# A change to a kernel

A Trainium2 kernel in Tile for eight cores. Each change is traced through the code before it is run; then its result is given, and at the end why.

## The inputs

From the reference program:

~~~python
kernel_name = 'mk_xattn_ffn_d1_seqx_r2_27e98e'
~~~

The reference program's inputs, by name, type and shape, before any split over the cores:

~~~text
x: bfloat16 [1, 4096, 512]
ctx_1024: bfloat16 [1, 3202, 512]
L0_xattn_Wq: bfloat16 [512, 512]
L0_xattn_bq: bfloat16 [512]
L0_xattn_Wk: bfloat16 [512, 512]
L0_xattn_bk: bfloat16 [512]
L0_xattn_Wv: bfloat16 [512, 512]
L0_xattn_bv: bfloat16 [512]
L0_xattn_Wo: bfloat16 [512, 512]
L0_xattn_bo: bfloat16 [512]
L0_ffn_W_experts: bfloat16 [8, 512, 512]
L0_ffn_b_experts: bfloat16 [8, 512]
L0_ffn_W_router: bfloat16 [8, 512]
L0_ffn_b_router: bfloat16 [8]
~~~

## The kernel

This version passes the check below. Parts that the changes do not touch are left out, as marked.

~~~python
import numpy as np
import concourse.bass as bass
from concourse import mybir
BF = mybir.dt.bfloat16
F32 = mybir.dt.float32
AF = mybir.ActivationFunctionType
OP = mybir.AluOpType
PSUM = bass.MemoryType.PSUM
D = 512
NK = 4
H = 16
E = 32
HG = 4
S = 3202
SH = 384
REP = S - 8 * SH
NX = REP - 128
SQ = SH // 2
NB = 4
SCALE = 1.0 / float(np.sqrt(E))
EPS = 1e-5
NEXP = 8
GROUP = 3
LAG = 2
FIRST = 6
NEAR = 1
PER = 4.7
TURNS = 37
START = 2.25
DENSE = 1500
FILL = 512
SAFE = 60.0
QMAX, KMAX = 19.0, 25.0
WARM = 9
def input_shard_spec():
    return {
        "x": (None, ("core_a", "core_b", "hbm"), None),
        "L0_ffn_W_experts": (("core_a", "core_b", "hbm"), None, None),
    }
def _consts():
    ident = np.eye(128, dtype=np.float32)
    m2 = np.zeros((128, HG, H), np.float32)
    for p in range(128):
        for g in range(HG):
            m2[p, g, 4 * g + p // 32] = 1.0
    c1 = np.concatenate([ident, m2.reshape(128, 64)], axis=1)
    vm = np.zeros((32, 512), np.float32)
    for r in range(32):
        vm[r, 32 * (r // 2):32 * (r // 2) + 32] = 1.0
    return c1, vm
def kernel(tc, ins, outs):
# ... lines 52 to 55 left out
    ET = mybir.EngineType
    AX = mybir.AxisListType.X
    c1_np, vm_np = _consts()
    with tc.tile_pool(name="cst", bufs=1) as cst, \
            tc.tile_pool(name="big", bufs=1) as big, \
            tc.tile_pool(name="pp", bufs=10) as pp, \
            tc.tile_pool(name="wk", bufs=2) as wk:
        xq = big.tile([128, 4, D], BF, name="xq")
# ... lines 64 to 66 left out
        c1f = cst.tile([128, 192], BF, name="c1f")
        nc.gpsimd.dma_start(out=c1f[:], in_=nc.inline_tensor(c1_np, name="c1tab")[:])
        ident = c1f[:, 0:128]
        xo = big.tile([128, 4, D], BF, name="xo")
# ... lines 71 to 73 left out
        xe = big.tile([NX, D], BF, name="xe")
        nc.scalar.dma_start(out=xe[:], in_=ctx[0, 8 * SH + 128:S, :])
        wk_t = cst.tile([128, NK, D], BF, name="wk_t")
        nc.sync.dma_start(out=wk_t[:], in_=ins["L0_xattn_Wk"].rearrange("(k p) o -> p k o", p=128))
        bk_r = cst.tile([1, D], BF, name="bk_r")
        nc.gpsimd.dma_start(out=bk_r[:], in_=ins["L0_xattn_bk"].rearrange("(a o) -> a o", a=1))
        bq16 = cst.tile([16, 4, E], BF, name="bq16")
        nc.gpsimd.dma_start(out=bq16[:], in_=ins["L0_xattn_bq"].rearrange("(h a e) -> h a e", a=1, e=E).to_broadcast([16, 4, E]))
        wk_own = cst.tile([128, NK, 2 * E], BF, name="wk_own")
        nc.sync.dma_start(out=wk_own[:], in_=ins["L0_xattn_Wk"].rearrange("(k p) o -> p k o", p=128)[:, :, bass.ds(pid * (2 * E), 2 * E)])
        bk_own = cst.tile([1, 2 * E], BF, name="bk_own")
        nc.sync.dma_start(out=bk_own[:], in_=ins["L0_xattn_bk"][bass.ds(pid * (2 * E), 2 * E)].rearrange("(a o) -> a o", a=1))
        wq_t = cst.tile([128, NK, D], BF, name="wq_t")
        nc.sync.dma_start(out=wq_t[:], in_=ins["L0_xattn_Wq"].rearrange("(k p) o -> p k o", p=128))
        rept = cst.tile([64, 2, 4, E], BF, name="rept")
        wv_t = cst.tile([128, NK, D], BF, name="wv_t")
        nc.sync.dma_start(out=wv_t[:], in_=ins["L0_xattn_Wv"].rearrange("(k p) o -> p k o", p=128))
        bvb = cst.tile([128, D], BF, name="bvb")
        nc.gpsimd.dma_start(out=bvb[:], in_=ins["L0_xattn_bv"].rearrange("(a o) -> a o", a=1).to_broadcast([128, D]))
        wv_own = cst.tile([128, NK, 2 * E], BF, name="wv_own")
        nc.sync.dma_start(out=wv_own[:], in_=ins["L0_xattn_Wv"].rearrange("(k p) o -> p k o", p=128)[:, :, bass.ds(pid * (2 * E), 2 * E)])
        bv_own = cst.tile([128, 2 * E], BF, name="bv_own")
        nc.sync.dma_start(out=bv_own[:], in_=ins["L0_xattn_bv"][bass.ds(pid * (2 * E), 2 * E)].rearrange("(a o) -> a o", a=1).to_broadcast([128, 2 * E]))
        vmask = cst.tile([32, D], BF, name="vmask")
        nc.gpsimd.dma_start(out=vmask[:], in_=nc.inline_tensor(vm_np, name="vmtab")[:])
        wraw = big.tile([128, NK, D], BF, name="wraw")
        xb = big.tile([128, NB, D], BF, name="xb")
        wo_t = cst.tile([128, NK, D], BF, name="wo_t")
        bo_r = cst.tile([1, D], BF, name="bo_r")
        wr = cst.tile([8, D], BF, name="wr")
        br_r = cst.tile([1, NEXP], BF, name="br_r")
        be_t = cst.tile([8, D], BF, name="be_t")
        def late_loads():
            for dst, corner, src in (
                (wraw[:], wraw[0:1, 0, 0:1], ins["L0_ffn_W_experts"][0].rearrange("(t p) i -> p t i", p=128)),
                (wr[:], wr[0:1, 0:1], ins["L0_ffn_W_router"][:, :]),
                (xb[:], xb[0:1, 0, 0:1], x[0].rearrange("(t p) d -> p t d", p=128)),
                (wo_t[:], wo_t[0:1, 0, 0:1], ins["L0_xattn_Wo"].rearrange("(k p) o -> p k o", p=128)),
                (bo_r[:], bo_r[0:1, 0:1], ins["L0_xattn_bo"].rearrange("(a o) -> a o", a=1)),
                (br_r[:], br_r[0:1, 0:1], ins["L0_ffn_b_router"].rearrange("(a o) -> a o", a=1)),
                (be_t[:], be_t[0:1, 0:1], ins["L0_ffn_b_experts"][:, :]),
            ):
                nc.vector.memset(corner, 0.0)
                nc.sync.dma_start(out=dst, in_=src)
        zw = cst.tile([128, 512], BF, name="zw")
        nc.vector.memset(zw[:], 0.0)
        neghalf = cst.tile([128, 4], F32, name="neghalf")
        nc.vector.memset(neghalf[:], -0.5)
        ones32 = cst.tile([128, 32], BF, name="ones32")
        nc.vector.memset(ones32[:], 1.0)
        ones_w = cst.tile([1, SH], BF, name="ones_w")
        nc.vector.memset(ones_w[:], 1.0)
        ones_r = ones_w[:, 0:128]
        limits = cst.tile([1, 2], F32, name="limits")
        nc.vector.memset(limits[:, 0:1], QMAX ** 2)
        nc.vector.memset(limits[:, 1:2], KMAX ** 2)
        KR = [big.tile([64, 8, SQ], BF, name=f"KR{h}") for h in range(2)]
        VA = [big.tile([128, 8, 3, E], BF, name=f"VA{h}") for h in range(2)]
        QR = [big.tile([128, 8, 4, 32], BF, name=f"QR{h}") for h in range(2)]
        WA = big.tile([128, 8, NK, D], BF, name="WA")
        YA = [nc.dram_tensor(f"ya{b}", [8, 128, D], BF) for b in range(NB - 1)]
        YA += [big.tile([128, 8, D // 2], BF, name=f"YA3{h}") for h in range(2)]
        k_own = [big.tile([64, 8, SQ], BF, name=f"k_own{h}") for h in range(2)]
        v_own = [big.tile([128, 3, 8 * E], BF, name=f"v_own{h}") for h in range(2)]
        VX = big.tile([128, 2 * E], BF, name="VX")
        VE = big.tile([32, 2 * E], BF, name="VE")
        q_own = [big.tile([128, 8, 128], BF, name=f"q_own{h}") for h in range(2)]
        wt_own = big.tile([128, NK, D], BF, name="wt_own")
        cT = big.tile([128, NK, SH + REP], BF, name="cT")
        KT = big.tile([128, 2, 25 * 128], BF, name="KT")
        kbd = big.tile([128, 2, HG, 32], BF, name="kbd")
        vbd = big.tile([32, 2, D], BF, name="vbd")
        pex = big.tile([32, NB, 128], BF, name="pex")
        cex = big.tile([128, NK, 32], BF, name="cex")
        xT = big.tile([128, NK, 4, 128], BF, name="xT")
        wrT = cst.tile([128, NK, NEXP], BF, name="wrT")
        bqf = cst.tile([128, H], F32, name="bqf")
# ... lines 151 to 153 left out
        blocks = cst.tile([128, 4, 32], BF, name="blocks")
        qm = cst.tile([128, 4, 32], BF, name="qm")
        ql_max = cst.tile([128, 1], F32, name="ql_max")
        QF = [big.tile([128, 8, 4, 32], BF, name=f"QF{h}") for h in range(2)]
        far = cst.tile([128, 4], BF, name="far")
        unsafe = cst.tile([1, 32], BF, name="unsafe")
        everyone = cst.tile([1, 8, 32], BF, name="everyone")
        redo = cst.tile([1, 1], mybir.dt.int32, name="redo")
        YX = nc.dram_tensor("yx", [8, 128, NB * D], BF)
# ... lines 163 to 166 left out
        ) as cc, tc.manual_schedule(engines={ET.PE, ET.Activation, ET.DVE}):
            def share(dst, src, sem, **pat):
                inc = cc.remote_dma_broadcast_einops(dst, src, remote_sem=cc.sems[sem], **pat)
                cc.wait_inc(cc.sems[sem], inc, acquire=[dst])
            def copy(eng, dst, src):
                if eng == 0:
                    nc.scalar.activation(dst, src, AF.Copy)
                else:
                    nc.vector.tensor_copy(dst, src)
            def k_pair(hh, c, kp):
                for k in range(NK + 1):
                    for u in range(4):
                        col = (2 * (c + u // 2) + hh) * E
                        nc.tensor.matmul(
                            kp[32 * u:32 * u + 32, :],
                            lhsT=wk_t[:, k, col:col + E] if k < NK else bk_r[:, col:col + E],
                            rhs=cT[:, k, (u % 2) * SQ:(u % 2 + 1) * SQ] if k < NK else ones_w[:, 0:SQ], start=(k == 0), stop=(k == NK))
            def k_own_copy(hh, c, kp, engs):
                for d in range(2):
                    copy(engs[d], k_own[hh][:, c + d:c + 4:2, :], kp[64 * d:64 * d + 64, :, :])
            def k_replicated(hh, alloc, eng):
# ... lines 188 to 195 left out
                kex = wk.tile([128, NX], BF, name="kex")
# ... lines 197 to 202 left out
            def v_replicated(alloc):
                vp = alloc([128, 2, 2 * E])
                kinds = ((VX, 128, cT[:, :, SH:SH + 128]), (VE, 32, cex[:]))
                for j, (dst, rows, src) in enumerate(kinds):
                    for k in range(NK):
                        nc.tensor.matmul(vp[0:rows, j, :], lhsT=src[:, k, :], rhs=wv_own[:, k, :], start=(k == 0), stop=(k == NK - 1))
                for j, (dst, rows, src) in enumerate(kinds):
                    nc.vector.tensor_tensor(dst[:], vp[0:rows, j, :], bv_own[0:rows, :], OP.add)
            def q_heads(hh, c0, n, alloc):
                qp = alloc([128, n, 128])
                for c in range(c0, c0 + n):
                    h = 2 * c + hh
                    for k in range(NK):
                        for i in range(4):
                            nc.tensor.matmul(qp[32 * i:32 * i + 32, c - c0, :], lhsT=wq_t[:, k, h * E:(h + 1) * E], rhs=xT[:, k, i, :], start=(k == 0), stop=(k == NK - 1))
                bias = bqf[:].rearrange("p (c h) -> p h c", h=2)[:, hh, c0:c0 + n]
                nc.vector.tensor_tensor(q_own[hh][:, c0:c0 + n, :], qp[:], bias.unsqueeze(2).to_broadcast([128, n, 128]), OP.add)
            def v_tile(hh, t, alloc):
                vp = alloc([128, 8 * E])
                for k in range(NK):
                    nc.tensor.matmul(
                        vp[:].rearrange("p (c e) -> p c e", e=E),
                        lhsT=cT[:, k, t * 128:(t + 1) * 128],
                        rhs=wv_t[:, k, :].rearrange("p (c h e) -> p h c e", h=2, e=E)[:, hh], start=(k == 0), stop=(k == NK - 1))
                nc.vector.tensor_tensor(
                    v_own[hh][:, t, :].rearrange("p (c e) -> p c e", e=E), vp[:].rearrange("p (c e) -> p c e", e=E),
                    bvb[:].rearrange("p (c h e) -> p h c e", h=2, e=E)[:, hh], OP.add)
            def share_k(hh):
                share(KR[hh][:], k_own[hh][:], 4 * hh, rearrange="R p S f -> S p R f")
            def share_q(hh):
                share(QR[hh][:].rearrange("p r g q -> p r (g q)"), q_own[hh][:], 4 * hh + 1, rearrange="R p S f -> S p R f")
            def share_v(hh):
                share(VA[hh][:], v_own[hh][:], 4 * hh + 2, rearrange="R p t (S f) -> S p R t f")
            def query(rows, b, g, src):
                return src[b // 2][rows, 4 * (b % 2):4 * (b % 2) + 4, g, :]
            def replicate(hh, r, alloc, eng):
                kp = alloc([128, SH])
                for u in range(2):
                    nc.tensor.matmul(kp[:, u * SQ:(u + 1) * SQ], lhsT=rept[:, u].rearrange("p i e -> p (i e)"), rhs=KR[hh][:, r, :], start=True, stop=True)
                copy(eng, KT[:, hh, r * SH:(r + 1) * SH], kp[:])
            def spread_v(hh):
                nc.vector.tensor_tensor(
                    vbd[:, hh].rearrange("p (j d) -> p j d", d=E),
                    VE[:, hh * E:(hh + 1) * E].unsqueeze(1).to_broadcast([32, H, E]),
                    vmask[:].rearrange("p (j d) -> p j d", d=E), OP.mult)
            def square_keys(hh, square):
                nc.gpsimd.memset(xsq, 0.0)
                square(ksq, KR[hh][:].rearrange("p r s -> p (r s)"))
                for n, rest in ((0, KT[0:32, hh, 8 * SH:8 * SH + 128]), (128, kbd[0:32, hh, 0, :])):
                    square(xsq[:, n:n + rest.shape[1]], rest)
            def square_pool(dst, src):
                nc.gpsimd.tensor_tensor(dst, src, src, OP.mult)
            def square_act(dst, src):
                nc.scalar.activation(dst, src, AF.Square)
            def square_queries(hh):
                square_pool(qsq, QR[hh][:].rearrange("p r g q -> p (r g q)"))
            head = c1f[:, 128:132]
            def far_keys(hh, t):
                for c in range(12):
                    nc.tensor.matmul(t[:, 2 * c:2 * c + 2], lhsT=ksq[:, c * 128:(c + 1) * 128], rhs=head[0:64, 0:2], start=True, stop=True)
                for c in range(2):
                    nc.tensor.matmul(t[:, 24 + c:25 + c], lhsT=xsq[:, c * 128:(c + 1) * 128], rhs=head[0:32, 0:1], start=True, stop=True)
                nc.vector.tensor_reduce(far[:, 2 * hh + 1:2 * hh + 2], t[:, 0:26], AX, OP.max)
            def far_queries(hh, t):
                for c in range(8):
                    nc.tensor.matmul(t[:, 4 * c:4 * c + 4], lhsT=qsq[:, c * 128:(c + 1) * 128], rhs=head, start=True, stop=True)
                nc.vector.tensor_reduce(far[:, 2 * hh:2 * hh + 1], t[:, 0:32], AX, OP.max)
            def farthest(col, n, t):
                for j in range(n):
                    nc.tensor.matmul(t[:, j, :], lhsT=far[:, col + j:col + j + 1], rhs=ident, start=True, stop=True)
                sq = wk.tile([1, 2], F32, name="sq")
                nc.vector.tensor_reduce(sq[:, 0:n], t[:, 0:n, :], AX, OP.max)
                return sq
            def set_queries(hh, okb, t):
                nc.tensor.matmul(t[:], lhsT=ones_r, rhs=okb[:], start=True, stop=True)
                okc = wk.tile([128, 1], F32, name="okc")
                nc.vector.tensor_copy(okc[:], t[:])
                nc.vector.tensor_scalar(QF[hh][:], QR[hh][:], okc[:], None, OP.mult)
            def bound_test(hh, t):
                sq = farthest(2 * hh, 2, t)
                ok = wk.tile([1, 4], F32, name="ok")
                nc.vector.tensor_tensor(ok[:, 0:2], sq[:], limits[:], OP.is_le)
                nc.vector.tensor_tensor(ok[:, 2:3], sq[:, 0:1], sq[:, 1:2], OP.mult)
                nc.vector.scalar_tensor_tensor(ok[:, 3:4], ok[:, 2:3], (SAFE / SCALE) ** 2, ok[:, 0:1], OP.is_le, OP.mult)
                okb = wk.tile([1, 1], BF, name="okb")
                nc.vector.tensor_tensor(okb[:], ok[:, 3:4], ok[:, 1:2], OP.mult)
                nc.vector.tensor_scalar(unsafe[:, hh:hh + 1], okb[:], -1.0, 1.0, OP.mult, OP.add)
                return okb
            with tc.tile_pool(name="ps0", bufs=1, space=PSUM) as ps0:
                spots = [0]
                def alloc0(shape, dt=F32):
                    spots[0] += 1
                    return ps0.tile(shape, dt, name=f"ps{(spots[0] - 1) % 6}")
                scr = wk.tile([128, 1], F32, name="scr")
                nc.scalar.activation(scr[:], neghalf[:, 0:1], AF.Exp)
                wps = ps0.tile([128, 512], F32, name="kpa1")
                for i in range(WARM):
                    nc.tensor.matmul(wps[:], lhsT=zw[:, 0:128], rhs=zw[:], start=True, stop=True)
                def transpose_rows(src, rows, dst, eng):
                    tp = alloc0([128, NK, 128], BF)
                    for k in range(NK):
                        nc.tensor.transpose(tp[:, k, 0:rows], src[:, k * 128:(k + 1) * 128], ident[0:rows, 0:rows])
                    copy(eng, dst, tp[:, :, 0:rows])
                st4 = wk.tile([128, 4, 6], F32, name="st4", bufs=1)
# ... lines 307 to 315 left out
                mv4 = wk.tile([128, 4, 2], F32, name="mv4", bufs=1)
                for i in range(4):
                    nc.vector.bn_aggr(mv4[:, i, :], st4[:, i, :])
                ve4 = wk.tile([128, 4], F32, name="ve4", bufs=1)
                nc.vector.tensor_scalar(ve4[:], mv4[:, :, 1], EPS, None, OP.add)
                rs4 = wk.tile([128, 4], F32, name="rs4", bufs=1)
# ... lines 322 to 327 left out
                kpa = [ps0.tile([128, 2, SQ], F32, name=f"kpa{h}", bufs=1) for h in range(2)]
# ... lines 329 to 347 left out
                for r in range(8):
                    if r == 3:
                        far_keys(0, ps0.tile([128, 64], F32, name="kpa0"))
                    if r == 5:
                        sq = farthest(1, 1, ps0.tile([1, 2, 128], F32, name="kpa1"))
                    replicate(0, r, lambda shape: ps0.tile(shape, F32, name=spot[r]), int(r in (1, 3)))
                okk = wk.tile([1, 1], BF, name="okk", bufs=1)
                nc.vector.tensor_tensor(okk[:], sq[:, 0:1], limits[:, 1:2], OP.is_le)
                kpm = ps0.tile([128, 1], F32, name="kpa0")
                nc.tensor.matmul(kpm[:], lhsT=ones_r, rhs=okk[:], start=True, stop=True)
                first = query(slice(0, 128), 0, 0, QR)
                fsq = wk.tile([128, 4, 32], BF, name="fsq", bufs=1)
                nc.vector.tensor_tensor(fsq[:], first, first, OP.mult)
                ql = ps0.tile([128, 128], F32, name="ps2")
# ... lines 362 to 364 left out
                v_tile(0, 0, lambda shape: ps0.tile(shape, F32, name="ps5"))
            with tc.tile_pool(name="psr", bufs=1, space=PSUM, reuse_waits="tile") as psr:
                def misc(shape, dt=F32):
                    if state["last bank"]:
                        return state["last bank"](shape, dt)
                    return psr.tile(shape, dt, name=f"bank{(state['pair'] + 1) % 2}")
                quartets = []
                for b in range(NB):
                    for pair in range(2):
                        for gl in range(2):
                            for q in range(6):
                                quartets.append((b, pair, (gl, q)))
                        if pair == 0:
                            quartets.append((b, None, None))
                units = [(m, i) for m in range(len(quartets)) for i in range(4)]
                groups = [units[k:k + GROUP] for k in range(0, len(units), GROUP)]
                acc = {}
                state = {"pair": -1, "last": -1, "n": -1, "open": False, "last bank": None, "busy": -9, "hold": -1}
                miscq = []
                def later(delay, fn, length=1, wait=0, light=False):
                    miscq.append((delay, fn, length, state["n"] + wait, light))
                def value(kt, hh):
                    return VA[hh][:, kt // 3, kt % 3, :] if kt < 24 else VX[:, hh * E:(hh + 1) * E]
                def part(m, c):
                    b, pair, pay = quartets[m]
                    if pair is None:
                        return 24, c
                    return 4 * pay[1] + c, 2 * pair + pay[0]
                def emit_extra(hh):
                    t = misc([32, 2, 128])
                    for bb in range(2):
                        for g in range(HG):
                            nc.tensor.matmul(t[:, bb, :], lhsT=kbd[:, hh, g, :], rhs=query(slice(0, 128), 2 * hh + bb, g, QF), start=(bb == 0 and g == 0), stop=(g == HG - 1), skip_group_check=True)
                    nc.scalar.activation(pex[:, 2 * hh:2 * hh + 2, :], t[:], AF.Exp, scale=SCALE)
                def emit_scores(n, us, idle):
                    s = psr.tile([128, GROUP, 512], F32, name="s", bufs=2)
                    if idle:
                        for j in range(0, idle, 512):
                            f = min(512, idle - j)
                            nc.tensor.matmul(s[:, j // 512, 0:f], lhsT=zw[:, 0:128], rhs=zw[:, 0:f], start=True, stop=True)
                    for c in range(4):
                        for j, (m, i) in enumerate(us):
                            rows = slice(32 * i, 32 * i + 32)
                            b = quartets[m][0]
                            kt, g = part(m, c)
                            nc.tensor.matmul(s[:, j, c * 128:(c + 1) * 128], lhsT=KT[rows, b // 2, kt * 128:(kt + 1) * 128], rhs=qm[rows, :, :] if b == g == 0 else query(rows, b, g, QF), start=True, stop=True)
                    p = pp.tile([128, GROUP, 512], BF, name="p")
                    k = len(us)
                    nc.scalar.activation(p[:, 0:k, :], s[:, 0:k, :], AF.Exp, scale=SCALE)
                    ph = pp.tile([128, GROUP, 256], BF, name="ph", bufs=9)
                    for j, u in enumerate(us):
                        where[u] = (p, ph, j)
                    return lambda eng: eng.tensor_tensor(ph[:, 0:k, :], p[:, 0:k, 0:256], p[:, 0:k, 256:512], OP.add)
                where = {}
                def start_pair(b, pair):
                    while state["open"]:
                        miscq.pop(0)[1]()
                    state["pair"] += 1
                    a = psr.tile([128, 2, 2, 128], F32, name=f"bank{state['pair'] % 2}")
                    acc[(b, pair)] = a
                    for gl in range(2):
                        g = 2 * pair + gl
                        nc.tensor.matmul(a[:, 0, gl, :], lhsT=vbd[:, b // 2, g * 128:(g + 1) * 128], rhs=pex[:, b, :], start=(gl == 0), stop=False, skip_group_check=True)
                        nc.tensor.matmul(a[:, 1, gl, :], lhsT=vmask[:, g * 128:(g + 1) * 128], rhs=pex[:, b, :], start=False, stop=False, skip_group_check=True)
                def emit_pv(m, pair, part_of=None):
                    b = quartets[m][0]
                    a = acc[(b, pair)]
                    whole = quartets[m][1] is None
                    for which in ([part_of] if whole else [0]):
                        for c in (range(2 * pair, 2 * pair + 2) if whole else range(2 * part_of, 2 * part_of + 2)):
                            kt, g = part(m, c)
                            for i in range(4):
                                p, _, j = where[(m, i)]
                                nc.tensor.matmul(a[32 * i:32 * i + 32, which, g - 2 * pair, :], lhsT=ones32[:] if which else value(kt, b // 2), rhs=p[:, j, c * 128:(c + 1) * 128], start=False, stop=False, skip_group_check=True)
                def emit_sum(m, c):
                    b, pair, pay = quartets[m]
                    a = acc[(b, pair)]
                    if True:
                        for i in range(4):
                            _, ph, j = where[(m, i)]
                            nc.tensor.matmul(a[32 * i:32 * i + 32, 1, pay[0], :], lhsT=ones32[:], rhs=ph[:, j, c * 128:(c + 1) * 128], start=False, stop=(pay == (1, 5) and c == 1), skip_group_check=True)
                attnT = {}
                def finish_pair(b, pair, now=False):
                    a = acc.pop((b, pair))
                    if pair == 0:
                        attnT[b] = wk.tile([128, HG, 128], BF, name="attnT")
                    rc = wk.tile([128, 2, 128], F32, name="rc", bufs=1)
                    if now:
                        src = a
                    else:
                        src = wk.tile([128, 2, 2, 128], F32, name="ac", bufs=1)
                        nc.vector.tensor_copy(src[:], a[:])
                    def divide(gl):
                        nc.vector.reciprocal(rc[:, gl, :], src[:, 1, gl, :])
                        nc.vector.tensor_tensor(attnT[b][:, 2 * pair + gl, :], src[:, 0, gl, :], rc[:, gl, :], OP.mult)
                    for gl in range(2):
                        if now:
                            divide(gl)
                        else:
                            spread.append((True, lambda gl=gl: divide(gl)))
                spread = []
                def wo_matmuls(b, o, ks, last):
                    for k in ks:
                        nc.tensor.matmul(o, lhsT=attnT[b][:, k, :], rhs=wo_t[:, k, :], start=(k == 0), stop=(k == last))
                def gate_logits(x2, t):
                    for k in range(NK):
                        nc.tensor.matmul(t[:], lhsT=x2[:, k, :], rhs=wrT[:, k, :], start=(k == 0), stop=False)
                    nc.tensor.matmul(t[:], lhsT=ones_r, rhs=br_r[:], start=False, stop=True)
                    lg = wk.tile([128, NEXP], F32, name="lg")
                    nc.vector.tensor_copy(lg[:], t[:])
                    m8 = wk.tile([128, 8], F32, name="m8")
                    nc.vector.max(m8[:], lg[:])
                    nm = wk.tile([128, 1], F32, name="nm")
                    nc.vector.tensor_scalar(nm[:], m8[:, 0:1], -1.0, None, OP.mult)
                    return lg, m8, nm
                def gate_weights(lg, m8, nm):
                    ex = wk.tile([128, NEXP], F32, name="ex")
                    sm = wk.tile([128, 1], F32, name="sm")
                    nc.scalar.activation(ex[:], lg[:], AF.Exp, bias=nm[:], accum_out=sm[:])
                    rsm = wk.tile([128, 1], F32, name="rsm")
                    nc.vector.reciprocal(rsm[:], sm[:])
                    wm = wk.tile([128, NEXP], F32, name="wm")
                    nc.vector.scalar_tensor_tensor(wm[:], lg[:], m8[:, 1:2], ex[:], OP.is_ge, OP.mult)
                    w = wk.tile([128, NEXP], F32, name="w")
                    nc.vector.tensor_scalar(w[:], wm[:], rsm[:], None, OP.mult)
                    wb = wk.tile([128, NEXP], BF, name="wbb")
                    nc.vector.tensor_copy(wb[:], w[:])
                    return w, wb
                def transposed(xn, t):
                    for k in range(NK):
                        nc.tensor.transpose(t[:, k, :], xn[:, k * 128:(k + 1) * 128], ident)
                    x2 = wk.tile([128, NK, 128], BF, name="x2")
                    nc.vector.tensor_copy(x2[:], t[:])
                    return x2
                def transposed_weights(wb, t):
                    nc.tensor.transpose(t[:], wb[:], ident)
                    wT = wk.tile([8, 128], BF, name="wT")
                    nc.vector.tensor_copy(wT[:], t[:])
                    return wT
                sel = wq_t[0:8, 2:4, :].rearrange("p a (b q) -> p (a b) q", q=128)
                turn = [0]
                def spread_weights(wT, e0, t):
                    for j in range(4):
                        nc.tensor.matmul(t[:, j, :], lhsT=sel[:, e0 + j, :], rhs=wT[:], start=True, stop=True)
                def scaled_rows(x2, wB):
                    t = wk_t[:, turn[0] % 4, :].rearrange("p (k q) -> p k q", k=NK)
                    turn[0] += 1
                    nc.vector.tensor_tensor(t, x2[:], wB.unsqueeze(1).to_broadcast([128, NK, 128]), OP.mult)
                    return t
                def layernorm(src, dst):
                    st = wk.tile([128, 6], F32, name="st")
                    nc.vector.bn_stats(st[:], src)
                    mv = wk.tile([128, 2], F32, name="mv")
                    nc.vector.bn_aggr(mv[:], st[:])
                    ve = wk.tile([128, 1], F32, name="ve")
                    nc.vector.tensor_scalar(ve[:], mv[:, 1:2], EPS, None, OP.add)
                    rs = wk.tile([128, 1], F32, name="rs")
                    nc.gpsimd.tensor_tensor(rs[:], ve[:], neghalf[:, 0:1], OP.pow)
                    return lambda: nc.vector.tensor_scalar(dst, src, mv[:, 0:1], rs[:], OP.subtract, OP.mult)
                def bound_all():
                    nc.vector.tensor_reduce(redo[:], everyone[:].rearrange("p r f -> p (r f)"), AX, OP.max)
                def ffn_stages(b):
                    st = {}
                    def wo(ks):
                        def f():
                            if ks[0] == 0:
                                st["o"] = misc([128, D])
                                nc.tensor.matmul(st["o"][:], lhsT=ones_r, rhs=bo_r[:], start=True, stop=False)
                            for k in ks:
                                nc.tensor.matmul(st["o"][:], lhsT=attnT[b][:, k, :], rhs=wo_t[:, k, :], start=False, stop=(k == NK - 1))
                            state["open"] = ks[-1] < NK - 1
                            if not state["open"]:
                                state["busy"] = state["n"]
                                st["x1"] = wk.tile([128, D], F32, name="x1")
                                nc.vector.tensor_tensor(st["x1"][:], st["o"][:], xb[:, b, :], OP.add)
                                st["xn"] = wk.tile([128, D], BF, name="xn")
                                spread.append((False, layernorm(st["x1"][:], st["xn"][:])))
                        return f
                    def tr():
                        st["x2"] = transposed(st["xn"], misc([128, NK, 128], BF))
                    def logits():
                        st["lg"] = gate_logits(st["x2"], misc([128, NEXP]))
                    def gate():
                        st["w"], st["wb"] = gate_weights(*st["lg"])
                    def wtr():
                        st["wT"] = transposed_weights(st["wb"], misc([8, 128], BF))
                    def moe(e, ks):
                        def f():
                            if ks[0] == 0:
                                if e == 0:
                                    gate()
                                st["z"] = misc([128, D])
                            for k in ks:
                                nc.tensor.matmul(st["z"][:], lhsT=st["x2"][:, k, :], rhs=WA[:, e, k, :], start=(k == 0), stop=(k == NK - 1))
                            state["open"] = ks[-1] < NK - 1
                            if not state["open"]:
                                nc.vector.scalar_tensor_tensor(st["x1"][:], st["z"][:], st["w"][:, e:e + 1], st["x1"][:], OP.mult, OP.add)
                        return f
                    def bias():
                        t = misc([128, D])
                        nc.tensor.matmul(t[:], lhsT=st["wT"][:], rhs=be_t[:], start=True, stop=True)
                        yb = wk.tile([128, D], BF, name="yb")
                        nc.vector.tensor_tensor(yb[:], t[:], st["x1"][:], OP.add)
                        share(YA[b][:], yb[:], 7 + b, repeat="R p f -> S R p f")
                        nc.sync.dma_start(out=out[0].rearrange("(r t p) d -> t r p d", r=8, p=128)[b], in_=YA[b][:])
                    later(1, wo([0, 1]), 2, wait=4)
                    later(0, wo([2, 3]))
                    later(3, tr, light=True)
                    later(2, logits, light=True)
                    for e in range(NEXP):
                        later(1, moe(e, [0, 1]), 2)
                        later(0, moe(e, [2, 3]))
                        if e == 1:
                            later(1, wtr, light=True)
                    later(1, bias, light=True)
                    if b == 2:
                        later(1, bound_all)
                        nc.gpsimd.tensor_copy(sel, ident[0:8, 0:8].unsqueeze(2).to_broadcast([8, NEXP, 128]))
                def w_tr(k):
                    def f():
                        t = misc([128, NK, 128], BF)
                        for o in range(4):
                            nc.tensor.transpose(t[:, o, :], wraw[:, o, k * 128:(k + 1) * 128], ident)
                        nc.vector.tensor_copy(wt_own[:, k, :], t[:].rearrange("p o c -> p (o c)"))
                        if k == NK - 1:
                            share(WA[:], wt_own[:], 3, repeat="R p k o -> S p R k o")
                    return f
                def wr_tr():
                    t = misc([128, NK, NEXP], BF)
                    for k in range(NK):
                        nc.tensor.transpose(t[:, k, :], wr[:, k * 128:(k + 1) * 128], ident[0:8, 0:8])
                    nc.vector.tensor_copy(wrT[:], t[:])
                def v_first(t):
                    v_tile(0, t, misc)
                    if t == 2:
                        share_v(0)
                ok = {}
                def other(shape):
                    return psr.tile(shape, F32, name="bank1")
                def test(hh, alloc):
                    ok[hh] = bound_test(hh, alloc([1, 2, 128]))
                    if hh:
                        share(everyone[:], unsafe[:], 8 + NB, repeat="R p f -> S p R f")
                later(1, lambda: v_first(1))
                later(1, lambda: far_queries(0, other([128, 64])))
                later(1, lambda: v_first(2))
                later(0, lambda: test(0, other))
                later(1, lambda: v_replicated(misc))
                later(0, lambda: set_queries(0, ok[0], other([128, 1])))
                for k in range(NK):
                    later(1 if k else 4, w_tr(k))
                later(1, wr_tr, light=True)
                def k_late(c):
                    kp = misc([128, 1, SQ])
                    k_pair(1, c, kp[:, 0, :])
                    for d in range(2):
                        copy(1, k_own[1][:, c + d, :], kp[64 * d:64 * d + 64, 0, :])
                    if c == 6:
                        share_k(1)
                def q_late(c):
                    q_heads(1, c, 2, misc)
                    if c == 6:
                        share_q(1)
                def v_late(t):
                    v_tile(1, t, misc)
                    if t == 2:
                        share_v(1)
                for c in range(0, 8, 2):
                    later(1, lambda c=c: k_late(c))
                for c in range(0, 8, 2):
                    later(1, lambda c=c: q_late(c))
                for t in range(3):
                    later(1, lambda t=t: v_late(t))
                later(1, lambda: k_replicated(1, misc, 1))
                def replicate_late(r):
                    return lambda: replicate(1, r, misc, 1)
                later(2, lambda: (replicate_late(0)(), square_keys(1, square_pool), square_queries(1)), light=True)
                for r in range(1, 4):
                    later(1, replicate_late(r), light=True)
                later(1, lambda: far_keys(1, misc([128, 64])), light=True)
                later(1, replicate_late(4), light=True)
                later(1, lambda: far_queries(1, misc([128, 64])), light=True)
                later(1, replicate_late(5), light=True)
                later(1, lambda: test(1, misc), light=True)
                later(1, replicate_late(6), light=True)
                later(1, lambda: set_queries(1, ok[1], misc([128, 1])), light=True)
                later(1, replicate_late(7), light=True)
                later(1, lambda: (spread_v(1), emit_extra(1)), light=True)
                tail = []
                sums = []
                switch = []
                for m in range(len(quartets)):
                    b, pair, pay = quartets[m]
                    ready = (4 * m + 3) // GROUP
                    if pay == (0, 0):
                        tail += sums
                        sums = []
                        if m:
                            tail.append((0, 0, lambda b=b - (pair == 0), pair=pair: end_pair(b, 1 - pair)))
                        switch.append(ready + LAG if m else FIRST)
                        tail.append((switch[-1], START, lambda b=b, pair=pair: start_pair(b, pair)))
                        if pair:
                            tail += [(0, 2, lambda m=m - 1, h=h: emit_pv(m, 1, h)) for h in range(2)]
                    tail += [(ready + LAG, 2, lambda m=m, pair=pair, h=h: emit_pv(m, pair or 0, h)) for h in range(2)]
                    if pair is not None:
                        sums += [(ready + LAG + 1, 1, lambda m=m, c=c: emit_sum(m, c)) for c in range(2)]
                        if len(sums) > 4:
                            tail += sums[:2]
                            sums = sums[2:]
                tail += sums
                def end_pair(b, pair):
                    finish_pair(b, pair)
                    state["hold"] = state["n"]
                    if pair == 1:
                        ffn_stages(b)
                def drain(n, most=9):
                    cost = 0
                    while tail and cost < most and tail[0][0] <= n:
                        _, c, fn = tail.pop(0)
                        fn()
                        cost += c
                    return cost
                def run_misc(n):
                    if not miscq or n <= state["hold"]:
                        return 0
                    delay, fn, length, first, light = miscq[0]
                    left, ahead = 99, 0
                    for ready, c, _ in tail:
                        if c == START:
                            left = max(ready - n, int(ahead / PER))
                            break
                        ahead += c
                    if n < max(state["last"] + delay, first) or left <= length + NEAR:
                        return 0
                    miscq.pop(0)
                    fn()
                    state["last"] = n
                    return 2 if light else 1
                square_queries(0)
                fold = None
                ran = cost = 0
                past = []
                for n, us in enumerate(groups):
                    state["n"] = n
                    past.append(384 + int(128 * cost) + (0, 1024, 150, 2048)[ran])
                    spare = 2 * DENSE - sum(past[-2:])
                    spare = max(0, min(spare // 64 * 64, 1024 if n > FIRST else 512 * (n > 0)))
                    past[-1] += spare
                    nxt = emit_scores(n, us, spare)
                    if fold:
                        fold(nc.gpsimd if spread and spread[0][0] or state["busy"] == n - 1 else nc.vector)
                    fold = nxt
                    if n == FIRST - 2:
                        emit_extra(0)
                        state["hold"] = n + 1
                    if n == FIRST - 1:
                        spread_v(0)
                    if spread:
                        spread.pop(0)[1]()
                    turns = n >= TURNS
                    if turns and sum(c for r, c, _ in tail if r <= n) < 27:
                        cost = 0 if n % 2 else drain(n, 10)
                    else:
                        cost = drain(n, 8)
                    ran = 0
                    if cost == 0 or cost <= 6 and not turns or miscq and miscq[0][4]:
                        ran = run_misc(n)
                        if ran and cost == 0 and miscq and miscq[0][0] == 0 and run_misc(n):
                            ran = 3
                fold(nc.vector)
                while tail:
                    drain(len(groups) + LAG + 9)
                finish_pair(NB - 1, 1, now=True)
                while spread or len(miscq) > 8 or 0 < len(miscq) <= 2 or state["open"]:
                    (spread if spread else miscq).pop(0)[1]()
            with tc.tile_pool(name="pst", bufs=1, space=PSUM, reuse_waits="tile") as pst:
                def bank(n, shape, dt=F32):
                    return pst.tile(shape, dt, name=f"t{n}")
                def fill(n):
                    for _ in range(n):
                        nc.tensor.matmul(warm[:], lhsT=zw[:, 0:128], rhs=zw[:], start=True, stop=True)
                spare_banks = [0]
                def spare_bank(shape, dt):
                    spare_banks[0] += 1
                    return bank(4 + spare_banks[0] % 3, shape, dt)
                state["last bank"] = spare_bank
                def more(n):
                    for _ in range(n):
                        if len(miscq) > 2:
                            miscq.pop(0)[1]()
                        else:
                            fill(2)
                b = NB - 1
                HD = D // 2
                warm = bank(3, [128, 512])
                o = bank(0, [128, D])
                nc.tensor.matmul(o[:], lhsT=ones_r, rhs=bo_r[:], start=True, stop=False)
                nc.tensor.matmul(o[:], lhsT=ident, rhs=xb[:, b, :], start=False, stop=False)
                for k in range(NK):
                    if k == 2:
                        more(2)
                    if k == 3:
                        fill(1)
                    nc.tensor.matmul(o[:], lhsT=attnT[b][:, k, :], rhs=wo_t[:, k, :], start=False, stop=(k == NK - 1))
                xn = wk.tile([128, D], BF, name="xn")
                apply = layernorm(o[:], xn[:])
                more(2)
                apply()
                x1 = wk.tile([128, D], F32, name="x1")
                nc.vector.tensor_copy(x1[:], o[:])
                more(2)
                x2 = transposed(xn, bank(1, [128, NK, 128], BF))
                fill(2)
                lg = gate_logits(x2, bank(2, [128, NEXP]))
                yb = [wk.tile([128, HD], BF, name=f"ybh{h}", bufs=1) for h in range(2)]
                HALF = NEXP // 2
                z = [bank(n, [128, D]) for n in (3, 4, 5, 6)]
                def expert(e):
                    for k in range(NK):
                        nc.tensor.matmul(z[e][:], lhsT=x2[:, k, :], rhs=WA[:, e, k, :], start=(k == 0), stop=(k == NK - 1))
                def add(e):
                    nc.vector.scalar_tensor_tensor(x1[:], z[e][:], w[:, e:e + 1], x1[:], OP.mult, OP.add)
                expert(0)
                expert(1)
                w, wb = gate_weights(*lg)
                while miscq:
                    miscq.pop(0)[1]()
                add(0)
                wT = transposed_weights(wb, bank(2, [8, 128], BF))
                expert(2)
                add(1)
                wB = bank(7, [128, HALF, 128])
                spread_weights(wT, HALF, wB)
                expert(3)
                xw = []
                for e in range(HALF):
                    xw.append(scaled_rows(x2, wB[:, e, :]))
                add(2)
                add(3)
                for h in range(2):
                    cols = slice(h * HD, (h + 1) * HD)
                    t = bank(h, [128, HD])
                    nc.tensor.matmul(t[:], lhsT=wT[:], rhs=be_t[:, cols], start=True, stop=False)
                    for e in range(HALF):
                        for k in range(NK):
                            nc.tensor.matmul(t[:], lhsT=xw[e][:, k, :], rhs=WA[:, HALF + e, k, cols], start=False, stop=(e == HALF - 1 and k == NK - 1))
                    nc.vector.tensor_tensor(yb[h][:], t[:], x1[:, cols], OP.add)
                    share(YA[b + h][:], yb[h][:], 7 + b + h, repeat="R p f -> S p R f")
                    (nc.scalar if h else nc.sync).dma_start(out=out[0].rearrange("(r t p) d -> t p r d", r=8, p=128)[b][:, :, h * HD:(h + 1) * HD], in_=YA[b + h][:])
            again = nc.values_load(redo[:], min_val=0, max_val=1, skip_runtime_bounds_check_because="the largest of comparisons, 0 or 1")
            with tc.If(again >= 1, preferred_fallthrough_block=False), tc.tile_pool(name="pse", bufs=1, space=PSUM) as pse:
                exact = wraw[:].rearrange("p b (g q) -> p b g q", g=HG)
                chunks = [(512 * c, min(512, 8 * SH + 128 - 512 * c)) for c in range(7)]
                def spot(name, shape, dt=F32):
                    return pse.tile(shape, dt, name=name)
                def scores(hh, c, qc, i):
                    rows = slice(32 * i, 32 * i + 32)
                    off, w = chunks[c]
                    extra = NX if c == 6 else 0
                    t = spot("sc", [128, 512])
                    nc.tensor.matmul(t[:, 0:w], lhsT=qc[rows, :], rhs=KT[rows, hh, off:off + w], start=True, stop=True)
                    if extra:
                        nc.tensor.matmul(t[:, w:w + NX], lhsT=qc[rows, :], rhs=kbd[rows, hh, 0, NX * i:NX * i + NX], start=True, stop=True)
                    return t[:, 0:w + extra], w + extra
                pe = xq[:, 2, :]
                pt = xq[:, 3, :].rearrange("p (j q) -> p j q", j=4)
                for b in range(NB):
                    hh = b // 2
                    with tc.For_i(0, HG, 1) as g:
                        qc = wk.tile([128, 128], BF, name="qc", bufs=1)
                        nc.vector.tensor_copy(
                            qc[:].rearrange("p (r a q) -> p r a q", r=4, a=1), QR[hh][:, 4 * (b % 2):4 * (b % 2) + 4, bass.ds(g, 1), :])
                        ob = wk.tile([128, 4, E], BF, name="ob", bufs=1)
                        for i in range(4):
                            mx = wk.tile([128, 7], F32, name="emx", bufs=1)
                            sm = wk.tile([128, 8], F32, name="esm", bufs=1)
                            for c in range(7):
                                v, _ = scores(hh, c, qc, i)
                                nc.vector.tensor_reduce(mx[:, c:c + 1], v, AX, OP.max)
                            nc.vector.tensor_reduce(sm[:, 7:8], mx[:], AX, OP.max)
                            nc.vector.tensor_scalar(sm[:, 7:8], sm[:, 7:8], -SCALE, None, OP.mult)
                            o = spot("pv", [128, E])
                            for c in range(7):
                                v, w = scores(hh, c, qc, i)
                                nc.scalar.activation(pe[:, 0:w], v, AF.Exp, scale=SCALE, bias=sm[:, 7:8], accum_out=sm[:, c:c + 1])
                                tp = spot("tp", [128, 4, 128], BF)
                                for j in range((w + 127) // 128):
                                    n = min(128, w - 128 * j)
                                    kt = 4 * c + j
                                    nc.tensor.transpose(tp[0:n, j, :], pe[:, 128 * j:128 * j + n], ident)
                                    nc.vector.tensor_copy(pt[0:n, j, :], tp[0:n, j, :])
                                    nc.tensor.matmul(
                                        o[:], lhsT=pt[0:n, j, :], rhs=value(kt, hh) if kt < 25 else VE[0:NX, hh * E:hh * E + E],
                                        start=(kt == 0), stop=(kt == 25))
                            nc.vector.tensor_reduce(sm[:, 7:8], sm[:, 0:7], AX, OP.add)
                            nc.vector.reciprocal(sm[:, 7:8], sm[:, 7:8])
                            nc.vector.tensor_scalar(ob[:, i, :], o[:], sm[:, 7:8], None, OP.mult)
                        tp = spot("tp", [128, 4, 128], BF)
                        nc.tensor.transpose(tp[:, 0, :], ob[:].rearrange("p i e -> p (i e)"), ident)
                        nc.vector.tensor_copy(exact[:, b, bass.ds(g, 1), :], tp[:, 0:1, :])
                    o = spot("big", [128, D])
                    nc.tensor.matmul(o[:], lhsT=ones_r, rhs=bo_r[:], start=True, stop=False)
                    for k in range(NK):
                        nc.tensor.matmul(o[:], lhsT=exact[:, b, k, :], rhs=wo_t[:, k, :], start=False, stop=(k == NK - 1))
                    x1 = wk.tile([128, D], F32, name="x1")
                    nc.vector.tensor_tensor(x1[:], o[:], xb[:, b, :], OP.add)
                    xn = wk.tile([128, D], BF, name="xn")
                    layernorm(x1[:], xn[:])()
                    x2 = transposed(xn, spot("tr", [128, NK, 128], BF))
                    w, wb = gate_weights(*gate_logits(x2, spot("small", [128, NEXP])))
                    wT = transposed_weights(wb, spot("small2", [8, 128], BF))
                    for e in range(NEXP + 1):
                        z = spot("big", [128, D])
                        if e < NEXP:
                            for k in range(NK):
                                nc.tensor.matmul(z[:], lhsT=x2[:, k, :], rhs=WA[:, e, k, :], start=(k == 0), stop=(k == NK - 1))
                            nc.vector.scalar_tensor_tensor(x1[:], z[:], w[:, e:e + 1], x1[:], OP.mult, OP.add)
                        else:
                            nc.tensor.matmul(z[:], lhsT=wT[:], rhs=be_t[:], start=True, stop=True)
                            nc.vector.tensor_tensor(wt_own[:, b, :], z[:], x1[:], OP.add)
                share(YX[:], wt_own[:].rearrange("p b d -> p (b d)"), 9 + NB, repeat="R p f -> S R p f")
                for b in range(NB):
                    nc.sync.dma_start(out=out[0].rearrange("(r t p) d -> t r p d", r=8, p=128)[b], in_=YX[:, :, b * D:(b + 1) * D])
~~~

## The check

Each version is built for the chip and then run in the instruction-level simulator with its race detector on. The run must end, and the outputs must be finite and agree with the reference within bounds. A version can fail by a data race, a semaphore race, a deadlock, NaN or inf, wrong values, a read of memory that it has not written, or a refusal by the build. The simulator fills memory that was never written with NaN and refuses most reads of bytes that still belong to an earlier tile. Tile gives a tile its slot at its first write; tiles of one tag take their slots in the order in which the code first writes them, while other ready work may be reordered; a deadlock over slots is found when the kernel is built. The race detector takes semaphore waits and drains, with what follows from them, as order. Queue order serves between TensorE's matmuls and transposes, except in the row-tile case below; on another engine it does not order a compute instruction's write after an earlier compute instruction's read, whatever the distance. It also counts as data races, when nothing orders them, two engines on one PSUM bank and 32-partition quadrant, reads included; two matmuls from different row tiles of one tiling mode into one bank and quadrant; and two Pool instructions in which different Q7 cores both read or both write the same 16 partitions, the cores being counted from each operand's start partition. A wait on an engine's compute instruction covers its earlier compute instructions. Most reads of SBUF or PSUM bytes last written under another tensor's name are refused, padding included.

## Change 1, to the kernel above

~~~diff
--- before.py
+++ after.py
@@ -567,7 +567,7 @@
                         nc.vector.tensor_tensor(yb[:], t[:], st["x1"][:], OP.add)
                         share(YA[b][:], yb[:], 7 + b, repeat="R p f -> S R p f")
                         nc.sync.dma_start(out=out[0].rearrange("(r t p) d -> t r p d", r=8, p=128)[b], in_=YA[b][:])
-                    later(1, wo([0, 1]), 2, wait=4)
+                    later(2, wo([0, 1]), 2, wait=3)
                     later(0, wo([2, 3]))
                     later(3, tr, light=True)
                     later(2, logits, light=True)
~~~

### Trace

1. There is one hunk, in `ffn_stages`. `later(1, wo([0, 1]), 2, wait=4)` becomes `later(2, wo([0, 1]), 2, wait=3)`. In the `miscq` tuple, delay goes from 1 to 2 and the first allowed group from n+4 to n+3. Length stays 2. It touches the emission time of the Wo matmuls, and so the bank0/bank1 tiles, `attnT`, `x1`, `xn` and the contents of `miscq` behind it. No shape, semaphore or operand changes.

2. What must precede `wo`? `end_pair(b, 1)` runs inside `drain(n)`. `finish_pair` emits the `ac` copy at once and appends two entries with `spread.append((True, lambda gl=gl: divide(gl)))`. These write `attnT[b][:, 2, :]` and `[:, 3, :]`. Columns 0 and 1 were written a pair earlier.

3. Question: can `wo` be emitted before a divide? The loop does `if spread: spread.pop(0)[1]()` before `run_misc(n)` in each group. With `spread` empty at the end of the pair, divides are emitted at n+1 and n+2. The first permitted `wo` is at n+3. Even with one older layernorm entry queued ahead, the divides fall at n+2 and n+3, and the pop at n+3 still precedes `run_misc`. `wo([2, 3])` follows later in the same FIFO queue. No read of unwritten `attnT` results.

4. Delay: `n < max(state["last"] + delay, first)`. `end_pair` sets `hold` to n, so no misc piece runs at n. If the last one ran at n-1, last+2 = n+1, and n+3 binds. With a backlog, `last + 2` can bind, which only delays. So the piece moves a group earlier when the queue is empty and can move a group later behind backlog.

5. Which bank does `o` get? `misc` takes `bank{(pair+1)%2}`. For b=0 the finished pair has index 1 (bank1). After `start_pair(1, 0)` the index is 2, the accumulator is bank0 and misc is bank1. `o` there must wait for the `ac` copy, which reads `a`; that copy was emitted in `finish_pair`, earlier on DVE. The divides read `ac`, not PSUM. That closes the slot wait.

6. Could `wo` run before `start_pair`, taking the bank of the next accumulator, and stay open? `run_misc` finds the START entry in `tail` and refuses when `left <= length + NEAR`, that is 3 or less. Should a piece be open anyway, `while state["open"]: miscq.pop(0)[1]()` closes it before the new accumulator tile. The popped item is then `wo([2, 3])`, whose attnT divides are already emitted by step 3.

7. Does the layernorm reach `tr`? The closing `wo` appends the apply step to `spread`, popped in the next group if the divides are gone; `tr` has delay 3. If `wo` ran at n+3 with one old entry, the divides are gone by that pop, so apply goes at n+4. `tr` comes later.

8. Could the shift starve `p` or `ph` slots (10 and 9)? `drain` depends on `tail`, n and the costs, not on `miscq`. Hence PV and sum matmuls keep their groups. `ran` alters only `spare`, the zero-weight fill matmuls into `s` ahead of the real start=True scores; `min(..., 1024)` keeps them within two of its three banks. `busy` merely selects `nc.gpsimd` or `nc.vector` for `fold`, an SBUF-only add, so the PSUM ban on GpSimd that the Trainium skill states is respected.

9. Middle and end trips. Tasks for `hh=1`, including `emit_extra(1)`, are queued ahead of `ffn_stages(0)`, so their order before b=2 is unaffected. ffn(2) queues 23 pieces: 2 Wo, tr, logits, 16 moe, wtr, bias and `bound_all`. The exit loop pops while more than 8 remain, or an accumulation is open, or one or two remain. Eight remaining means experts 5, 6, 7, bias and `bound_all`; three `more(2)` calls take six, and `while miscq` takes the last two. Fewer leftovers simply yield `fill(2)`. If an odd moe half is open, `state["open"]` forces its partner, so no half group crosses into the `pst` pool.

10. Rotating tags: `x1`, `xn`, `x2`, `w` and `attnT` have two slots. FIFO order finishes ffn(b-1) before ffn(b) writes its tiles, and b=3's `x1` overlaps only ffn(2)'s. `bound_all` still precedes `values_load(redo[:])`. No circular wait is seen.

11. Parts are left out, but none printed as left out is in the altered path. The riskiest access is `attnT[b][:, 3, :]` read by `wo([2, 3])` as early as n+3; `spread.pop(0)[1]()` ahead of `run_misc` closes it. Tile derives the semaphores. The forecast is a pass, with a small residue for schedule effects on slots.

Verdict before the run: it passes the check (chance of passing: 94 in 100).

### Result

The version deadlocked.

~~~text
concourse.bass_interp.DeadlockException: Deadlock detected!
Tile t4_6370 (needed by I-6371, InstMatmult from kernel.py::565) is waiting for a slot of tag 't4' (without tag= or offset=, a tile's tag is its name) of pool 'pst' (bufs=1); all of that tag's slots are held by t4_6348.
If the tiles on a line above must be live at the same time, raise bufs= for their tag or give some of them another tag.
Core 0, ins I-6373, InstTensorTensor from kernel.py::567 deadlocked waiting for instruction I-6371, InstMatmult from kernel.py::565 to complete in instruction I-6373
Core 0, ins I-6374, InstRemoteDMABroadcastHostgenTriggerAnt from kernel.py::169 deadlocked waiting for instruction I-6373, InstTensorTensor from kernel.py::567 to complete in instruction I-6374
Core 0, ins I-6375, InstRemoteWaitInc from kernel.py::170 deadlocked waiting for instruction I-6374, InstRemoteDMABroadcastHostgenTriggerAnt from kernel.py::169 to complete in instruction I-6375
Core 0, ins I-6376, InstDMACopy from kernel.py::569 deadlocked waiting for instruction I-6375, InstRemoteWaitInc from kernel.py::170 to complete in instruction I-6376
Core 0, ins I-6376, InstDMACopy from kernel.py::569 deadlocked waiting for instruction I-6374, InstRemoteDMABroadcastHostgenTriggerAnt from kernel.py::169 to complete in instruction I-6376
Core 0, ins I-6377, InstTensorReduce from kernel.py::525 deadlocked waiting for instruction I-6373, InstTensorTensor from kernel.py::567 to start in instruction I-6377
Core 0, ins I-6378, InstTensorScalarPtr from kernel.py::786 deadlocked waiting for instruction I-6377, InstTensorReduce from kernel.py::525 to start in instruction I-6378
Core 0, ins I-6380, InstMatmult from kernel.py::500 deadlocked waiting for instruction I-6371, InstMatmult from kernel.py::565 to start in instruction I-6380
Core 0, ins I-6382, InstTensorCopy from kernel.py::502 deadlocked waiting for instruction I-6380, InstMatmult from kernel.py::500 to complete in instruction I-6382
[cut]
~~~

## Trying a fix

The bias matmul of `ffn_stages(2)` (I-6371, line 565) needs `t4_6370`, but `t4_6348` holds the one slot. That holder is `z[1]`, written by `expert(1)` and released only by `add(1)`. `while miscq` emits the bias before `add(1)`, and its addition I-6373 (line 567) stands ahead of `add(1)` in the DVE order, so the wait is circular.

`spare_bank` rotates t5, t6, t4. The exit loop can leave eight, six, four or no pieces; the first three counts are three, two or one experts, then bias and `bound_all`. The bias then takes t5, t4 or t6. Only six gives t4, so the changed `later(2, wo([0, 1]), 2, wait=3)` shifted the backlog to six. As long as `while miscq` stands ahead of `add(0)` and `add(1)`, the bias needs a bank outside t3 and t4 whatever the backlog. Restarting the rotation before the last loop supplies t5 and keeps the new timing.

~~~diff
--- before.py
+++ after.py
@@ -788,4 +788,5 @@
                 expert(1)
                 w, wb = gate_weights(*lg)
+                spare_banks[0] = 0
                 while miscq:
                     miscq.pop(0)[1]()
~~~

At `while miscq` only bias and `bound_all` can remain, so the reset makes the bias take t5. Any earlier expert tile there has its DVE read already emitted, and `expert(2)` first writes `z[2]` on t5 after the bias read. No bank is added. The remaining risk is a race or another slot conflict that the shifted groups brought and the deadlock hid; the printed order shows none. Chance of passing: 91 in 100.

The patched version passed the check.

The run confirms that keeping the bias off t4 removes the circular wait; the patched version was not run on a chip. It does not print the backlog of six. The patch cures the fault and keeps the whole change. `expert(2)` must wait for the bias addition to read t5, as it also must without the patch when eight pieces are left. Emitting `add(0)` and `add(1)` before `while miscq:` would be another place to mend.

## Why change 1 failed

The deciding rule is the slot rule together with queue order: in `pst` (`bufs=1`), a bank's new tile waits for the old tile's last reader, and that reader must not be queued behind work that needs the new tile. Before the change no code kept the bias off t4. Only the backlog count did: with eight pieces left, for example, the bias is the fourth call of `spare_bank` and gets t5.

On a chip. The build stops while the instructions are being ordered, so no program exists and nothing reaches a chip.

The trace in hindsight. Step 9 went wrong. It worked out only eight leftovers and then said "Fewer leftovers simply yield `fill(2)`". That assumed the leftover count affects only idle filling, and never asked which bank the bias receives.

Stepping `spare_banks` through each possible exit count, and comparing the result with `bank(n, [128, D]) for n in (3, 4, 5, 6)` and with the place of `while miscq:` between `expert(1)` and `add(1)`, shows which count is fatal. Running the loop's emission by hand would then give the count. The patched version makes the bank independent of it.

Step 10's "No circular wait is seen" covered the two-slot `wk` tags and left out the one-slot `pst` banks. Step 9's piece count of 23 holds.

To carry over. When a change to piece timing alters how many queued pieces reach a tail section, run a rotating bank counter there for every possible leftover count. Compare each single-slot bank with tiles already written whose last reader is emitted later.
